# A change to a kernel

A Trainium2 kernel in Tile for eight cores. Each change is traced through the code before it is run; then its result is given, and at the end why.

## The inputs

From the reference program:

~~~python
kernel_name = 'mk_conv_attn_hybrid_d2_conv_nchw128_04632b'
def setup_float32(seed: int = 0):
    np.random.seed(seed)
    _w = jnp.asarray
    def _rec_inputs():
        import jax
        import jax.numpy as jnp
        _gk = jax.random.key(0)
        x = -0.0005207 + 1.001 * jax.random.normal(jax.random.fold_in(_gk, 1), (4, 128, 64, 64), jnp.float32)
        return x
    x = _rec_inputs()
    def _L0_conv_setup():
        import jax, jax.numpy as jnp
        import numpy as np
        B, C, H, W = (4, 128, 64, 64)
        MEDIA_C = 64
        key = jax.random.key(0)
        ks = jax.random.split(key, 5)
        return {'x': jax.random.normal(ks[0], (B, C, H, W), dtype=jnp.float32), 'wq': jax.random.normal(ks[1], (MEDIA_C, C), dtype=jnp.float32) * (1.0 / np.sqrt(C)), 'wk': jax.random.normal(ks[2], (MEDIA_C, C), dtype=jnp.float32) * (1.0 / np.sqrt(C)), 'wv': jax.random.normal(ks[3], (MEDIA_C, C), dtype=jnp.float32) * (1.0 / np.sqrt(C)), 'wo': jax.random.normal(ks[4], (C, MEDIA_C), dtype=jnp.float32) * (1.0 / np.sqrt(MEDIA_C))}
    _L0_conv_all = _L0_conv_setup()
    _L0_conv_in = {k: v for k, v in _L0_conv_all.items() if k in ('wq', 'wk', 'wv', 'wo', )}
    del _L0_conv_all
    def _L1_attn_setup():
        import jax, jax.numpy as jnp
        import numpy as np
        B, T, C = (4, 4096, 128)
        key = jax.random.key(0)
        k1, k2, k3, k4 = jax.random.split(key, 4)
        x = jax.random.normal(k1, (B, T, C), dtype=jnp.float32)
        Wq = jax.random.normal(k2, (C, C), dtype=jnp.float32) * C ** (-0.5)
        Wk = jax.random.normal(k3, (C, C), dtype=jnp.float32) * C ** (-0.5)
        Wv = jax.random.normal(k4, (C, C), dtype=jnp.float32) * C ** (-0.5)
        return {'x': x, 'Wq': Wq, 'Wk': Wk, 'Wv': Wv}
    _L1_attn_all = _L1_attn_setup()
    _L1_attn_in = {k: v for k, v in _L1_attn_all.items() if k in ('Wq', 'Wk', 'Wv', )}
    del _L1_attn_all
    def _L1_ffn_setup():
        import jax, jax.numpy as jnp
        import numpy as np
        BN_EPS = 1e-05
        key = jax.random.key(0)
        k1, k2, k3 = jax.random.split(key, 3)
        B, T, I, H = (64, 2048, 128, 128)
        x = jax.random.normal(k1, (B, T, I), dtype=jnp.float32)
        W = jax.random.normal(k2, (H, I), dtype=jnp.float32) * (1.0 / np.sqrt(I))
        V = jnp.linalg.qr(jax.random.normal(k3, (H, H), dtype=jnp.float32))[0]
        gamma = jnp.ones((H,), dtype=jnp.float32)
        beta = jnp.zeros((H,), dtype=jnp.float32)
        return {'x': x, 'W': W, 'V': V, 'gamma': gamma, 'beta': beta}
    _L1_ffn_all = _L1_ffn_setup()
    _L1_ffn_in = {k: v for k, v in _L1_ffn_all.items() if k in ('W', 'V', 'gamma', 'beta', )}
    del _L1_ffn_all
    return {
        "x": x,
        "L0_conv_wq": _L0_conv_in["wq"],
        "L0_conv_wk": _L0_conv_in["wk"],
        "L0_conv_wv": _L0_conv_in["wv"],
        "L0_conv_wo": _L0_conv_in["wo"],
        "L1_attn_Wq": _L1_attn_in["Wq"],
        "L1_attn_Wk": _L1_attn_in["Wk"],
        "L1_attn_Wv": _L1_attn_in["Wv"],
        "L1_ffn_W": _L1_ffn_in["W"],
        "L1_ffn_V": _L1_ffn_in["V"],
        "L1_ffn_gamma": _L1_ffn_in["gamma"],
        "L1_ffn_beta": _L1_ffn_in["beta"],
    }
def setup_inputs():
    return {k: jnp.asarray(v).astype(jnp.bfloat16) for k, v in setup_float32(0).items()}
~~~

## The kernel

This version passes the check below. Lines that stand in the diff are not repeated here, as marked.

~~~python
# ... lines 1 to 3 stand in the diff
from concourse.libnrt import (
    PhysicalAddress,
    get_dma_mask_from_physical,
    logical_to_physical_core_id,
)
from concourse.masks import make_identity
BF = mybir.dt.bfloat16
F32 = mybir.dt.float32
ACT = mybir.ActivationFunctionType
ALU = mybir.AluOpType
AX = mybir.AxisListType
ET = mybir.EngineType
# ... lines 16 to 23 stand in the diff
    base = arm.logical - arm.logical % 8
    phys = logical_to_physical_core_id(base + rank, arm.node_id_4, trn_type="TRN2")
    pa = PhysicalAddress.from_phys(phys, arm.pa.node_id)
    mask = get_dma_mask_from_physical(arm.pa.phys, phys)
    return pa.pnc, pa.rid, mask
def kernel(tc: tile.TileContext, ins: dict, outs: list) -> None:
    nc = tc.nc
    x = ins["x"]
    out = outs[0]
    V, S, T, P, Y = nc.vector, nc.scalar, nc.tensor, nc.gpsimd, nc.sync
    groups = [list(range(8))]
# ... lines 35 to 40 stand in the diff
        const = es.enter_context(tc.tile_pool(name="const", bufs=1))
        big = es.enter_context(tc.tile_pool(name="big", bufs=1))
        work = es.enter_context(tc.tile_pool(name="work", bufs=2))
        ppool = es.enter_context(tc.tile_pool(name="pp", bufs=4))
# ... lines 45 to 51 stand in the diff
        xa = big.tile([128, 4096], BF, name="xa")
        xr = x[:, :, :, :].rearrange("b c (s p hh) w -> b p c s (hh w)", p=2, hh=2)
        xf = x[:, :, :, :].rearrange("b c h w -> b c (h w)")
        def load_own(q):
            Y.dma_start(
                out=xo[:, 4 * q : 4 * q + 4, :],
                in_=xr[bass.ds(bat, 1), bass.ds(par, 1), :, 4 * q : 4 * q + 4, :],
            )
        def load_all(a, b):
            Y.dma_start(out=xa[:, a:b], in_=xf[bass.ds(bat, 1), :, a:b])
# ... lines 62 to 68 stand in the diff
            load_own(q)
        Wq = const.tile([128, 128], BF, name="Wq")
        Wk = const.tile([128, 128], BF, name="Wk")
        Wv = const.tile([128, 128], BF, name="Wv")
        Wf = const.tile([128, 128], BF, name="Wf")
        Vf = const.tile([128, 128], BF, name="Vf")
        gam = const.tile([128, 1], BF, name="gam")
        bet = const.tile([128, 1], BF, name="bet")
        ident = const.tile([128, 128], BF, name="ident")
        identf = const.tile([128, 128], F32, name="identf")
        make_identity(nc, ident[:])
        make_identity(nc, identf[:])
# ... lines 81 to 89 stand in the diff
        P.dma_start(out=Wf[:], in_=ins["L1_ffn_W"][:, :])
# ... lines 91 to 113 stand in the diff
        G2 = big.tile([128, 2048], BF, name="G2")
        t1 = big.tile([128, 16, 128], F32, name="t1")
        own = [big.tile([128, PAY], BF, name=f"own{q}") for q in range(4)]
# ... lines 117 to 153 stand in the diff
                    jb = 8 * g + k
# ... lines 155 to 166 stand in the diff
                tr_w(WkT[:], Wk[:], 128, 128)
                ps = psM.tile([128, 128], F32, name="m")
                T.matmul(ps[:], lhsT=WqT[:], rhs=WkT[:], start=True, stop=True)
# ... lines 170 to 364 stand in the diff
                                   op0=ALU.add, op1=ALU.subtract)
# ... lines 366 to 419 stand in the diff
~~~

## The check

Each version is built for the chip and then run in the instruction-level simulator with its race detector on. The run must end, and the outputs must be finite and agree with the reference within bounds. A version can fail by a data race, a semaphore race, a deadlock, NaN or inf, wrong values, a read of memory that it has not written, or a refusal by the build. The simulator fills memory that was never written with NaN and refuses most reads of bytes that still belong to an earlier tile. Tile gives a tile its slot at its first write; tiles of one tag take their slots in the order in which the code first writes them, while other ready work may be reordered; a deadlock over slots is found when the kernel is built.

## Change 1, to the kernel above

~~~diff
--- before.py
+++ after.py
@@ -1,3 +1,4 @@
+import numpy as np
 import concourse.bass as bass
 import concourse.tile as tile
 from concourse import mybir
@@ -16,8 +17,8 @@
 WARM = 12
 CH = 4
 SHIFT0 = 16.0
-NEG = -1.0e30
 PAY = 512 + 4 * 129
+LAG = 2
 def input_shard_spec():
     return {}
 def _target(arm, rank):
@@ -35,6 +36,10 @@
     pid = Y.partition_id()
     par = Y.snap(pid % 2)
     bat = Y.snap(pid // 2)
+    vpid = V.partition_id()
+    vpar = V.snap(vpid % 2)
+    vnot = V.snap((vpid + 1) % 2)
+    vhalf = V.snap((vpid % 2) * 2)
     from contextlib import ExitStack
     es = ExitStack()
     with es:
@@ -45,7 +50,7 @@
         wk = const.tile([64, 128], BF, name="wk")
         wq = const.tile([64, 128], BF, name="wq")
         wv = const.tile([64, 128], BF, name="wv")
-        wo = const.tile([128, 64], BF, name="wo")
+        wo = const.tile([128, 128], BF, name="wo")
         S.dma_start(out=wk[:], in_=ins["L0_conv_wk"][:, :])
         S.dma_start(out=wq[:], in_=ins["L0_conv_wq"][:, :])
         xo = big.tile([128, 16, 128], BF, name="xo")
@@ -62,7 +67,8 @@
         load_own(0)
         load_all(0, 1024)
         S.dma_start(out=wv[:], in_=ins["L0_conv_wv"][:, :])
-        S.dma_start(out=wo[:], in_=ins["L0_conv_wo"][:, :])
+        S.dma_start(out=wo[:, 0:64], in_=ins["L0_conv_wo"][:, :])
+        V.memset(wo[:, 64:128], 0.0)
         load_all(1024, 2560)
         load_all(2560, 4096)
         for q in range(1, 4):
@@ -81,9 +87,8 @@
         parf = const.tile([128, 1], F32, name="parf")
         pidx = const.tile([128, 1], mybir.dt.int32, name="pidx")
         mown = const.tile([128, 128], BF, name="mown")
-        moth = const.tile([128, 128], BF, name="moth")
         mhalf = const.tile([128, 4], F32, name="mhalf")
-        ones8 = const.tile([8, 1], F32, name="ones8")
+        sel = const.tile([16, 2], F32, name="sel")
         P.dma_start(out=Wq[:], in_=ins["L1_attn_Wq"][:, :])
         P.dma_start(out=Wk[:], in_=ins["L1_attn_Wk"][:, :])
         P.dma_start(out=Wv[:], in_=ins["L1_attn_Wv"][:, :])
@@ -91,23 +96,19 @@
         P.dma_start(out=Vf[:], in_=ins["L1_ffn_V"][:, :])
         P.dma_start(out=gam[:], in_=ins["L1_ffn_gamma"][:].rearrange("(p o) -> p o", o=1))
         P.dma_start(out=bet[:], in_=ins["L1_ffn_beta"][:].rearrange("(p o) -> p o", o=1))
-        P.memset(mown[:], 0.0)
+        P.memset(mown[:], 1.0)
         P.affine_select(
-            out=mown[:], in_=mown[:], compare_op=ALU.is_ge, fill=NEG, base=0,
+            out=mown[:], in_=mown[:], compare_op=ALU.is_ge, fill=0.0, base=0,
             pattern=[[1, 128]], channel_multiplier=-1,
         )
         V.memset(mhalf[:], -0.5)
-        V.memset(ones8[:], 1.0 / 8.0)
-        import numpy as np
+        tabs = nc.inline_tensor(np.tile(np.eye(2, dtype=np.float32) / 8.0, (8, 1)), name="seltab")
+        Y.dma_start(out=sel[:], in_=tabs[:, :])
         tab = nc.inline_tensor(
             np.repeat(np.array([[0.0], [1.0]], dtype=np.float32), 128, axis=0).reshape(2, 128, 1),
             name="partab",
         )
         Y.dma_start(out=parf[:], in_=tab[bass.ds(par, 1), :, :])
-        moth_f = const.tile([128, 1], F32, name="moth_f")
-        V.tensor_scalar(out=moth_f[:], in0=parf[:], scalar1=-NEG, scalar2=NEG, op0=ALU.mult, op1=ALU.add)
-        V.memset(moth[:], 1.0)
-        V.tensor_scalar(out=moth[:], in0=moth[:], scalar1=moth_f[:], scalar2=None, op0=ALU.mult)
         v1 = big.tile([128, 32, 65], BF, name="v1")
         V.memset(v1[:, :, 64:65], 1.0)
         G = big.tile([128, 2048], BF, name="G")
@@ -117,37 +118,39 @@
         oth = [big.tile([128, PAY], BF, name=f"oth{q}") for q in range(4)]
         for q in range(4):
             P.memset(own[q][:, 512:].rearrange("p (b d) -> p b d", d=129)[:, :, 128:129], 1.0)
-        t2T = big.tile([128, 16, 128], BF, name="t2T")
-        wx = big.tile([128, 16, WARM + 128], BF, name="wx")
-        ys = big.tile([128, 16, 128], BF, name="ys")
-        st6 = big.tile([128, 4, 6], F32, name="st6")
-        rows = big.tile([8, 256], F32, name="rows")
-        halo_o = big.tile([128, 16, WARM], BF, name="halo_o")
-        halo_i = big.tile([128, 17, WARM], BF, name="halo_i")
+        agp = [big.tile([128, 4, 128], BF, name=f"agp{q}") for q in range(2)]
+        for q in range(2):
+            P.memset(agp[q][:, :, 64:128], 0.0)
+        sto = big.tile([128, 4, 2, 2, 256], BF, name="sto")
+        stx = big.tile([128, 2, 2, 2, 256], BF, name="stx")
+        wxn = big.tile([128, WARM + 2048], BF, name="wxn")
+        t2n = big.tile([128, 2048], BF, name="t2n")
+        ys = big.tile([128, 2048], BF, name="ys")
+        st6 = big.tile([128, 8, 6], F32, name="st6")
+        rows = big.tile([16, 128], F32, name="rows")
         Dall = big.tile([128, 32], F32, name="Dall")
-        gath = big.tile([128, 8, 2048], BF, name="gath")
-        outc = big.tile([128, 2048], BF, name="outc")
-        V.memset(halo_i[:], 0.0)
+        gat = [big.tile([128, 8, 512], BF, name=f"gat{g}") for g in range(4)]
+        outc = [big.tile([128, 512], BF, name=f"outc{g}") for g in range(4)]
+        coll = es.enter_context(
+            tc.collective(
+                replica_groups=groups,
+                shared_outs=[o[:] for o in oth] + [rows[:], stx[:]] + [g[:] for g in gat],
+                sems=10,
+            )
+        )
         with (
             tc.psum_pool(name="psS", bufs=2) as psS,
             tc.psum_pool(name="psA", bufs=1) as psA,
             tc.psum_pool(name="psM", bufs=2) as psM,
         ):
-            at_ps = psM.tile([128, 128], F32, name="m")
-            T.matmul(at_ps[:], lhsT=wk[:], rhs=wq[:], start=True, stop=True)
-            AT = const.tile([128, 128], BF, name="AT")
-            V.tensor_copy(out=AT[:], in_=at_ps[:])
             def g_chunk(q):
                 ps = psM.tile([128, 512], F32, name="m")
                 T.matmul(ps[:], lhsT=AT[:], rhs=xo[:, 4 * q : 4 * q + 4, :], start=True, stop=True)
                 V.tensor_copy(out=G[:, 512 * q : 512 * q + 512], in_=ps[:])
-            g_chunk(0)
             def tr_w(dst, src, rows, cols):
                 ps = psM.tile([128, 128], F32, name="m")
                 T.matmul(ps[:cols, :rows], lhsT=src, rhs=ident[:rows, :rows], start=True, stop=True)
                 V.tensor_copy(out=dst, in_=ps[:cols, :rows])
-            wvT = const.tile([128, 64], BF, name="wvT")
-            tr_w(wvT[:], wv[:], 64, 128)
             def v_group(g):
                 ps = psM.tile([128, 8, 64], F32, name="m")
                 for k in range(8):
@@ -155,12 +158,14 @@
                     T.matmul(ps[:, k, :], lhsT=xa[:, jb * 128 : jb * 128 + 128], rhs=wvT[:],
                              start=(k == 0), stop=True, skip_group_check=True)
                 V.tensor_copy(out=v1[:, 8 * g : 8 * g + 8, 0:64], in_=ps[:])
-            woT = const.tile([64, 128], BF, name="woT")
+            AT = const.tile([128, 128], BF, name="AT")
+            wvT = const.tile([128, 64], BF, name="wvT")
+            woT = const.tile([128, 128], BF, name="woT")
             A2T = const.tile([128, 128], BF, name="A2T")
             WfT = const.tile([128, 128], BF, name="WfT")
             VfT = const.tile([128, 128], BF, name="VfT")
             def late_weights():
-                tr_w(woT[:], wo[:], 128, 64)
+                tr_w(woT[:], wo[:], 128, 128)
                 WqT = work.tile([128, 128], BF, name="WqT")
                 WkT = work.tile([128, 128], BF, name="WkT")
                 tr_w(WqT[:], Wq[:], 128, 128)
@@ -170,195 +175,241 @@
                 V.tensor_copy(out=A2T[:], in_=ps[:])
                 tr_w(WfT[:], Wf[:], 128, 128)
                 tr_w(VfT[:], Vf[:], 128, 128)
-            def transp4(src, dst, ps_name="m", rows=128):
-                ps = psM.tile([128, 512], F32, name=ps_name)
-                for k in range(4):
-                    T.matmul(ps[:rows, 128 * k : 128 * k + 128], lhsT=src[:, k, :], rhs=ident[:],
+            def transp(src, dst, nb):
+                ps = psM.tile([128, 512], F32, name="m")
+                for k in range(nb):
+                    T.matmul(ps[:, 128 * k : 128 * k + 128], lhsT=src[:, k, :], rhs=ident[:],
                              start=(k == 0), stop=True, skip_group_check=True)
-                V.tensor_copy(out=dst, in_=ps[:rows, :])
-            def layernorm(src, dst):
+                V.tensor_copy(out=dst, in_=ps[:, : 128 * nb])
+            def layernorm(src, dst, nb):
                 s6 = work.tile([128, 4, 6], F32, name="s6")
                 mv = work.tile([128, 4, 2], F32, name="mv")
-                for k in range(4):
+                for k in range(nb):
                     V.bn_stats(out=s6[:, k, :], in_=src[:, k, :])
-                for k in range(4):
+                for k in range(nb):
                     V.bn_aggr(out=mv[:, k, :], in_=s6[:, k, :])
                 ve = work.tile([128, 4], F32, name="ve")
-                V.tensor_scalar(out=ve[:], in0=mv[:, :, 1], scalar1=1e-5, scalar2=None, op0=ALU.add)
+                V.tensor_scalar(out=ve[:, 0:nb], in0=mv[:, 0:nb, 1], scalar1=1e-5, scalar2=None, op0=ALU.add)
                 rs = work.tile([128, 4], F32, name="rs")
-                P.tensor_tensor(out=rs[:], in0=ve[:], in1=mhalf[:], op=ALU.pow)
-                for k in range(4):
+                P.tensor_tensor(out=rs[:, 0:nb], in0=ve[:, 0:nb], in1=mhalf[:, 0:nb], op=ALU.pow)
+                for k in range(nb):
                     V.tensor_scalar(out=dst[:, k, :], in0=src[:, k, :], scalar1=mv[:, k, 0:1],
                                     scalar2=rs[:, k : k + 1], op0=ALU.subtract, op1=ALU.mult)
             accs = {}
+            now = [0.0]
+            queue = []
+            def later(delay, fn):
+                queue.append((now[0] + delay, fn))
+            def run_due(flush=False):
+                while queue and (flush or queue[0][0] <= now[0]):
+                    queue.pop(0)[1]()
+            def send_own(q):
+                for arm in tc.SwitchCoreId([ET.Pool], n=256):
+                    rank = arm.logical % 8
+                    pnc, rid, mask = _target(arm, rank ^ 1)
+                    coll.remote_dma(oth[q][:], own[q][:], remote_sem=coll.sems[q], pid=pnc,
+                                    routing_id=rid, dma_engine_mask=mask)
+            def wait_own(q):
+                coll.wait_inc(coll.sems[q], 16, acquire=[oth[q][:]])
             def l0_end(q):
                 acc = accs.pop(q)
                 D = Dall[:, 4 * q : 4 * q + 4]
                 V.tensor_copy(out=D, in_=acc[:, :, 64])
                 r = work.tile([128, 4], F32, name="r")
                 V.reciprocal(out=r[:], in_=D)
-                ag = work.tile([128, 4, 64], BF, name="ag")
-                V.tensor_tensor(out=ag[:], in0=acc[:, :, 0:64],
+                ag = agp[q % 2]
+                V.tensor_tensor(out=ag[:, :, 0:64], in0=acc[:, :, 0:64],
                                 in1=r[:].unsqueeze(2).broadcast_to([128, 4, 64]), op=ALU.mult)
-                agT = work.tile([64, 512], BF, name="agT")
-                transp4(ag, agT[:], rows=64)
-                ps = psM.tile([128, 4, 128], F32, name="m")
-                for k in range(4):
-                    T.matmul(ps[:, k, :], lhsT=agT[:, 128 * k : 128 * k + 128], rhs=woT[:],
-                             start=(k == 0), stop=False, skip_group_check=True)
-                    T.matmul(ps[:, k, :], lhsT=xo[:, 4 * q + k, :], rhs=ident[:],
-                             start=False, stop=True, skip_group_check=True)
-                tt = t1[:, 4 * q : 4 * q + 4, :]
-                V.tensor_copy(out=tt, in_=ps[:])
+                agT = work.tile([128, 512], BF, name="agT")
                 n = work.tile([128, 4, 128], BF, name="n")
-                layernorm(tt, n)
-                transp4(n, own[q][:, 0:512])
-                pv = psM.tile([128, 4, 128], F32, name="m")
-                for k in range(4):
-                    T.matmul(pv[:, k, :], lhsT=own[q][:, 128 * k : 128 * k + 128], rhs=Wv[:],
-                             start=(k == 0), stop=True, skip_group_check=True)
-                V.tensor_copy(out=own[q][:, 512:].rearrange("p (b d) -> p b d", d=129)[:, :, 0:128], in_=pv[:])
-                pg = psM.tile([128, 512], F32, name="m")
-                T.matmul(pg[:], lhsT=A2T[:], rhs=own[q][:, 0:512], start=True, stop=True)
-                V.tensor_copy(out=G2[:, 512 * q : 512 * q + 512], in_=pg[:])
-            pend = []
-            def l0_av(q, t, pt):
-                if t == 0:
-                    accs[q] = psA.tile([128, 4, 65], F32, name=f"acc{q % 2}")
-                acc = accs[q]
-                for jj in range(2):
+                def st1():
+                    transp(ag, agT[:], 4)
+                def st2():
+                    ps = psM.tile([128, 4, 128], F32, name="m")
                     for k in range(4):
-                        T.matmul(acc[:, k, :], lhsT=pt[:, jj, 128 * k : 128 * k + 128],
-                                 rhs=v1[:, 2 * t + jj, :],
-                                 start=(t == 0 and jj == 0 and k == 0), stop=(t == 15 and jj == 1),
-                                 skip_group_check=True)
-                if t == 15:
-                    l0_end(q)
+                        T.matmul(ps[:, k, :], lhsT=agT[:, 128 * k : 128 * k + 128], rhs=woT[:],
+                                 start=(k == 0), stop=False, skip_group_check=True)
+                        T.matmul(ps[:, k, :], lhsT=xo[:, 4 * q + k, :], rhs=ident[:],
+                                 start=False, stop=True, skip_group_check=True)
+                    tt = t1[:, 4 * q : 4 * q + 4, :]
+                    V.tensor_copy(out=tt, in_=ps[:])
+                    layernorm(tt, n, 4)
+                def st3():
+                    transp(n, own[q][:, 0:512], 4)
+                def st4():
+                    pv = psM.tile([128, 4, 128], F32, name="m")
+                    for k in range(4):
+                        T.matmul(pv[:, k, :], lhsT=own[q][:, 128 * k : 128 * k + 128], rhs=Wv[:],
+                                 start=(k == 0), stop=True, skip_group_check=True)
+                    V.tensor_copy(out=own[q][:, 512:].rearrange("p (b d) -> p b d", d=129)[:, :, 0:128],
+                                  in_=pv[:])
                     send_own(q)
-            coll = es.enter_context(
-                tc.collective(replica_groups=groups, shared_outs=[o[:] for o in oth] + [rows[:], halo_i[:], gath[:]], sems=7)
-            )
-            def send_own(q):
-                for arm in tc.SwitchCoreId([ET.Pool], n=256):
-                    rank = arm.logical % 8
-                    pnc, rid, mask = _target(arm, rank ^ 1)
-                    coll.remote_dma(oth[q][:], own[q][:], remote_sem=coll.sems[q], pid=pnc,
-                                    routing_id=rid, dma_engine_mask=mask)
-                coll.wait_inc(coll.sems[q], 16, acquire=[oth[q][:]])
-            for q in range(4):
-                for t in range(16):
-                    ps = psS.tile([128, 2, 512], F32, name="s")
+                def st5():
+                    pg = psM.tile([128, 512], F32, name="m")
+                    T.matmul(pg[:], lhsT=A2T[:], rhs=own[q][:, 0:512], start=True, stop=True)
+                    V.tensor_copy(out=G2[:, 512 * q : 512 * q + 512], in_=pg[:])
+                later(1.0, st1)
+                later(2.2, st2)
+                later(6.6, st3)
+                later(7.8, st4)
+                later(8.4, st5)
+            SC = 128.0 ** -0.5
+            def l1_end(q, h):
+                A = accs[q][h]
+                D = Dall[:, 16 + 4 * q + 2 * h : 16 + 4 * q + 2 * h + 2]
+                r = work.tile([128, 2], F32, name="r2")
+                V.reciprocal(out=r[:], in_=A[:, :, 128])
+                t2 = work.tile([128, 2, 128], F32, name="t2")
+                for k in range(2):
+                    V.scalar_tensor_tensor(out=t2[:, k, :], in0=A[:, k, 0:128],
+                                           scalar=r[:, k : k + 1], in1=t1[:, 4 * q + 2 * h + k, :],
+                                           op0=ALU.mult, op1=ALU.add)
+                V.tensor_copy(out=D, in_=A[:, :, 128])
+                n = work.tile([128, 2, 128], BF, name="n2")
+                layernorm(t2, n, 2)
+                t2b = work.tile([128, 2, 128], BF, name="t2b")
+                P.tensor_copy(out=t2b[:], in_=t2[:])
+                nT = work.tile([128, 256], BF, name="nT")
+                def st1():
+                    transp(n, nT[:], 2)
+                def st2():
+                    pw = psM.tile([128, 256], F32, name="m")
+                    T.matmul(pw[:], lhsT=WfT[:], rhs=nT[:], start=True, stop=True)
+                    V.bn_stats(out=st6[:, 2 * q + h, :], in_=pw[:])
+                    V.tensor_copy(out=sto[:, q, h, 0, :], in_=pw[:])
+                def st3():
+                    transp(t2b, sto[:, q, h, 1, :], 2)
+                later(3.2, st1)
+                later(4.2, st2)
+                later(4.8, st3)
+                if q == 2 and h == 1:
+                    later(5.0, exchange_a)
+            def l0_steps():
+                for q in range(4):
+                    for t in range(16):
+                        yield ("0", q, t)
+            def l1_steps():
+                for q in range(4):
+                    for kq in range(q + 1):
+                        for kb in range(4):
+                            yield ("1", q, kq, kb)
+            def emit_s(st):
+                ps = psS.tile([128, 2, 512], F32, name="s")
+                pt = ppool.tile([128, 2, 512], BF, name="pt")
+                if st[0] == "0":
+                    _, q, t = st
                     for jj in range(2):
                         jb = 2 * t + jj
                         T.matmul(ps[:, jj, :], lhsT=xa[:, jb * 128 : jb * 128 + 128],
                                  rhs=G[:, 512 * q : 512 * q + 512], start=True, stop=True)
-                    pt = ppool.tile([128, 2, 512], BF, name="pt")
                     S.activation(out=pt[:], in_=ps[:], func=ACT.Exp, bias=-SHIFT0, scale=1.0)
+                    now[0] += 0.91
                     if q == 0 and t % 4 == 0:
                         v_group(t // 4)
-                    if q == 0 and t == 12:
+                    if q == 0 and t == 10:
                         late_weights()
                     if t == 8 and q < 3:
                         g_chunk(q + 1)
-                    pend.append((q, t, pt))
-                    if len(pend) > 2:
-                        l0_av(*pend.pop(0))
-            for a in pend:
-                l0_av(*a)
-            pend.clear()
-            SC = 128.0 ** -0.5
-            def l1_end(q):
-                A = accs.pop(q)
-                D = Dall[:, 16 + 4 * q : 16 + 4 * q + 4]
-                for h in range(2):
-                    V.tensor_copy(out=D[:, 2 * h : 2 * h + 2], in_=A[h][:, :, 128])
-                r = work.tile([128, 4], F32, name="r")
-                V.reciprocal(out=r[:], in_=D)
-                t2 = work.tile([128, 4, 128], F32, name="t2")
-                for k in range(4):
-                    V.scalar_tensor_tensor(out=t2[:, k, :], in0=A[k // 2][:, k % 2, 0:128],
-                                           scalar=r[:, k : k + 1], in1=t1[:, 4 * q + k, :],
-                                           op0=ALU.mult, op1=ALU.add)
-                t2b = work.tile([128, 4, 128], BF, name="t2b")
-                P.tensor_copy(out=t2b[:], in_=t2[:])
-                n = work.tile([128, 4, 128], BF, name="n")
-                layernorm(t2, n)
-                nT = work.tile([128, 512], BF, name="nT")
-                transp4(n, nT[:])
-                pw = psM.tile([128, 4, 128], F32, name="m")
-                T.matmul(pw[:], lhsT=WfT[:], rhs=nT[:], start=True, stop=True)
-                V.bn_stats(out=st6[:, q, :], in_=pw[:].rearrange("p a b -> p (a b)"))
-                V.tensor_copy(out=wx[:, 4 * q : 4 * q + 4, WARM:], in_=pw[:])
-                P.tensor_copy(out=halo_o[:, 4 * q : 4 * q + 4, :], in_=wx[:, 4 * q : 4 * q + 4, 128:])
-                transp4(t2b, t2T[:, 4 * q : 4 * q + 4, :])
-            def l1_av(q, src, sb, d, pt, first, last):
-                if first:
-                    accs[q] = [psA.tile([128, 2, 129], F32, name=f"acc{h}") for h in range(2)]
-                A = accs[q]
-                for jj, (kt, kb) in enumerate(sb):
-                    for k in range(d, 4):
-                        T.matmul(A[k // 2][:, k % 2, :], lhsT=pt[:, jj, 128 * k : 128 * k + 128],
-                                 rhs=kt[:, 512 + 129 * kb : 512 + 129 * kb + 129],
-                                 start=(first and jj == 0 and k % 2 == 0), stop=last,
-                                 skip_group_check=True)
-                if last:
-                    l1_end(q)
-            for q in range(4):
-                steps = []
-                for kq in range(q + 1):
-                    for kb in range(4):
-                        d = kb if kq == q else 0
-                        steps.append((kq, kb, d, kq == q))
-                for si, (kq, kb, d, diag) in enumerate(steps):
-                    ps = psS.tile([128, 2, 512], F32, name="s")
-                    sb = []
+                else:
+                    _, q, kq, kb = st
+                    diag = kq == q
+                    d = kb if diag else 0
                     for jj, kt in enumerate((own[kq], oth[kq])):
                         T.matmul(ps[:, jj, 128 * d :], lhsT=kt[:, 128 * kb : 128 * kb + 128],
                                  rhs=G2[:, 512 * q + 128 * d : 512 * q + 512], start=True, stop=True)
-                        if diag:
-                            T.matmul(ps[:, jj, 128 * d : 128 * d + 128], lhsT=ident[:],
-                                     rhs=(mown if jj == 0 else moth)[:], start=False, stop=True,
-                                     skip_group_check=True)
-                        sb.append((kt, kb))
-                    pt = ppool.tile([128, 2, 512], BF, name="pt")
                     S.activation(out=pt[:, :, 128 * d :], in_=ps[:, :, 128 * d :], func=ACT.Exp,
                                  bias=0.0, scale=SC)
-                    pend.append((q, None, sb, d, pt, si == 0, si == len(steps) - 1))
-                    if len(pend) > 2:
-                        l1_av(*pend.pop(0))
-            for a in pend:
-                l1_av(*a)
-            pend.clear()
+                    if diag:
+                        blk = pt[:, 0, 128 * d : 128 * d + 128]
+                        V.tensor_tensor(out=blk, in0=blk, in1=mown[:], op=ALU.mult)
+                        blk = pt[:, 1, 128 * d : 128 * d + 128]
+                        V.tensor_scalar(out=blk, in0=blk, scalar1=parf[:], scalar2=None, op0=ALU.mult)
+                    now[0] += 1.08 * (4 - d) / 4
+                return pt
+            def emit_av(st, pt):
+                if st[0] == "0":
+                    _, q, t = st
+                    if t == 0:
+                        accs[q] = psA.tile([128, 4, 65], F32, name=f"acc{q % 2}")
+                    acc = accs[q]
+                    for jj in range(2):
+                        for k in range(4):
+                            T.matmul(acc[:, k, :], lhsT=pt[:, jj, 128 * k : 128 * k + 128],
+                                     rhs=v1[:, 2 * t + jj, :],
+                                     start=(t == 0 and jj == 0 and k == 0), stop=(t == 15 and jj == 1),
+                                     skip_group_check=True)
+                    if t == 15:
+                        l0_end(q)
+                else:
+                    _, q, kq, kb = st
+                    diag = kq == q
+                    d = kb if diag else 0
+                    first = kq == 0 and kb == 0
+                    if first:
+                        accs[q] = [psA.tile([128, 2, 129], F32, name=f"acc{h}") for h in range(2)]
+                    A = accs[q]
+                    for h in range(2):
+                        for jj, kt in enumerate((own[kq], oth[kq])):
+                            for k in range(max(d, 2 * h), 2 * h + 2):
+                                T.matmul(A[h][:, k % 2, :], lhsT=pt[:, jj, 128 * k : 128 * k + 128],
+                                         rhs=kt[:, 512 + 129 * kb : 512 + 129 * kb + 129],
+                                         start=(first and jj == 0 and k % 2 == 0),
+                                         stop=(diag and kb == 2 * h + 1 and jj == 1),
+                                         skip_group_check=True)
+                        if diag and kb == 2 * h + 1:
+                            l1_end(q, h)
+            def exchange_a():
+                for arm in tc.SwitchCoreId([ET.Pool], n=256):
+                    rank = arm.logical % 8
+                    pnc, rid, mask = _target(arm, rank ^ 1)
+                    pairs = [(0, 2)] if rank % 2 == 0 else [(0, 0), (1, 1)]
+                    for dst, src in pairs:
+                        coll.remote_dma(stx[:, dst], sto[:, src], remote_sem=coll.sems[5], pid=pnc,
+                                        routing_id=rid, dma_engine_mask=mask)
+            seq = list(l0_steps()) + list(l1_steps())
+            pend = []
+            with tc.manual_schedule(engines={ET.PE, ET.Activation}):
+                at_ps = psM.tile([128, 128], F32, name="m")
+                T.matmul(at_ps[:], lhsT=wk[:], rhs=wq[:], start=True, stop=True)
+                V.tensor_copy(out=AT[:], in_=at_ps[:])
+                g_chunk(0)
+                tr_w(wvT[:], wv[:], 64, 128)
+                for st in seq:
+                    if st[0] == "1" and st[2] == 0 and st[3] == 0:
+                        wait_own(st[1])
+                    pt = emit_s(st)
+                    pend.append((st, pt))
+                    if len(pend) > LAG:
+                        emit_av(*pend.pop(0))
+                    run_due()
+                for a in pend:
+                    emit_av(*a)
+                pend.clear()
+                run_due(flush=True)
             S.preload_act_table(ACT.Sigmoid)
-            mv = work.tile([128, 2], F32, name="bmv")
-            V.bn_aggr(out=mv[:], in_=st6[:].rearrange("p a b -> p (a b)"))
             stt = work.tile([128, 2], F32, name="stt")
-            V.tensor_copy(out=stt[:, 0:1], in_=mv[:, 0:1])
-            V.scalar_tensor_tensor(out=stt[:, 1:2], in0=mv[:, 0:1], scalar=mv[:, 0:1], in1=mv[:, 1:2],
+            V.bn_aggr(out=stt[:], in_=st6[:].rearrange("p a b -> p (a b)"))
+            V.scalar_tensor_tensor(out=stt[:, 1:2], in0=stt[:, 0:1], scalar=stt[:, 0:1], in1=stt[:, 1:2],
                                    op0=ALU.mult, op1=ALU.add)
-            row_ps = psM.tile([1, 2, 128], F32, name="m")
-            for k in range(2):
-                T.matmul(row_ps[:, k, :], lhsT=stt[:, k : k + 1], rhs=identf[:], start=(k == 0), stop=True,
-                         skip_group_check=True)
-            row = work.tile([1, 256], F32, name="row")
-            V.tensor_copy(out=row[:], in_=row_ps[:].rearrange("p a b -> p (a b)"))
+            row_ps = psM.tile([2, 128], F32, name="m")
+            T.matmul(row_ps[:], lhsT=stt[:], rhs=identf[:], start=True, stop=True)
+            row = work.tile([2, 128], F32, name="row")
+            V.tensor_copy(out=row[:], in_=row_ps[:])
             coll.remote_dma_broadcast_einops(rows[:], row[:], remote_sem=coll.sems[4],
                                              repeat="R p c -> S (R p) c")
+            coll.wait_inc(coll.sems[4], 16, acquire=[rows[:]])
             for arm in tc.SwitchCoreId([ET.Pool], n=256):
                 rank = arm.logical % 8
-                pnc, rid, mask = _target(arm, rank ^ 1)
-                o = rank % 2
-                coll.remote_dma(halo_i[:, o : o + 16, :], halo_o[:], remote_sem=coll.sems[5], pid=pnc,
-                                routing_id=rid, dma_engine_mask=mask)
-            coll.wait_inc(coll.sems[4], 16, acquire=[rows[:]])
-            coll.wait_inc(coll.sems[5], 16, acquire=[halo_i[:]])
+                if rank % 2 == 0:
+                    pnc, rid, mask = _target(arm, rank ^ 1)
+                    coll.remote_dma(stx[:, 1], sto[:, 3], remote_sem=coll.sems[5], pid=pnc,
+                                    routing_id=rid, dma_engine_mask=mask)
+                coll.wait_inc(coll.sems[5], 32, acquire=[stx[:]])
             st_ps = psM.tile([128, 2], F32, name="m")
-            for k in range(2):
-                T.matmul(st_ps[:, k : k + 1], lhsT=rows[:, 128 * k : 128 * k + 128], rhs=ones8[:],
-                         start=(k == 0), stop=True, skip_group_check=True)
+            T.matmul(st_ps[:], lhsT=rows[:], rhs=sel[:], start=True, stop=True)
             statv = work.tile([128, 2], F32, name="statv")
+            nm2 = work.tile([128, 1], F32, name="nm2")
             V.tensor_copy(out=statv[:], in_=st_ps[:])
-            nm2 = work.tile([128, 1], F32, name="nm2")
             V.tensor_tensor(out=nm2[:], in0=statv[:, 0:1], in1=statv[:, 0:1], op=ALU.mult)
             ve = work.tile([128, 1], F32, name="bve")
             V.scalar_tensor_tensor(out=ve[:], in0=statv[:, 1:2], scalar=1e-5, in1=nm2[:],
@@ -366,54 +417,74 @@
             bs = work.tile([128, 2], F32, name="bs")
             P.tensor_tensor(out=bs[:, 0:1], in0=ve[:], in1=mhalf[:, 0:1], op=ALU.pow)
             V.tensor_tensor(out=bs[:, 0:1], in0=bs[:, 0:1], in1=gam[:], op=ALU.mult)
-            V.tensor_tensor(out=nm2[:], in0=statv[:, 0:1], in1=bs[:, 0:1], op=ALU.mult)
-            V.tensor_tensor(out=bs[:, 1:2], in0=bet[:], in1=nm2[:], op=ALU.subtract)
-            V.tensor_scalar(out=wx[:, :, WARM:], in0=wx[:, :, WARM:], scalar1=bs[:, 0:1],
-                            scalar2=bs[:, 1:2], op0=ALU.mult, op1=ALU.add)
-            V.tensor_scalar(out=wx[:, :, 0:WARM], in0=halo_i[:, 0:16, :], scalar1=bs[:, 0:1],
-                            scalar2=bs[:, 1:2], op0=ALU.mult, op1=ALU.add)
+            V.scalar_tensor_tensor(out=bs[:, 1:2], in0=statv[:, 0:1], scalar=bs[:, 0:1], in1=bet[:],
+                                   op0=ALU.mult, op1=ALU.subtract)
             big0 = work.tile([128, 1], F32, name="big0")
             V.tensor_scalar(out=big0[:], in0=parf[:], scalar1=30000.0, scalar2=-30000.0,
                             op0=ALU.mult, op1=ALU.add)
-            V.tensor_scalar(out=wx[:, 0, 0:WARM], in0=wx[:, 0, 0:WARM], scalar1=parf[:],
+            def place(g, w, dst):
+                dv = dst.rearrange("p (s two t) -> p two s t", two=2, t=128)
+                ov = sto[:].rearrange("p q h w (s t) -> p q h w s t", t=128)
+                xv = stx[:].rearrange("p q h w (s t) -> p q h w s t", t=128)
+                return (
+                    (dv[:, bass.ds(vpar, 1)], ov[:, bass.ds(vhalf + g // 2, 1), g % 2, w]),
+                    (dv[:, bass.ds(vnot, 1)], xv[:, g // 2 : g // 2 + 1, g % 2, w]),
+                )
+            def norm(dst, src):
+                V.tensor_scalar(out=dst, in0=src, scalar1=bs[:, 0:1], scalar2=bs[:, 1:2],
+                                op0=ALU.mult, op1=ALU.subtract)
+            norm(wxn[:, 0:WARM], sto[:, 1, 1, 0, 256 - WARM :])
+            V.tensor_scalar(out=wxn[:, 0:WARM], in0=wxn[:, 0:WARM], scalar1=parf[:],
                             scalar2=big0[:], op0=ALU.mult, op1=ALU.add)
-        NC = 128 // CH
+            for g in range(4):
+                for dst, src in place(g, 0, wxn[:, WARM + 512 * g : WARM + 512 * g + 512]):
+                    norm(dst, src)
+            for g in range(4):
+                for dst, src in place(g, 1, t2n[:, 512 * g : 512 * g + 512]):
+                    V.tensor_copy(out=dst, in_=src)
+        NL = 512 // CH
         NG = 4
         with (
             tc.psum_pool(name="psR", bufs=2) as psR,
             tc.tile_pool(name="yp", bufs=3) as yp,
         ):
             def lanes(tl, g, off):
-                return tl[:, 4 * g : 4 * g + 4, off : off + (NC - 1) * CH + 1 : CH]
+                a = 512 * g + off
+                return tl[:, a : a + (NL - 1) * CH + 1 : CH]
             prev = [None] * NG
             for k in range(WARM + CH):
                 for g in range(NG):
                     if k < WARM:
-                        yt = yp.tile([128, 4, NC], BF, name=f"y{g}")
+                        yt = yp.tile([128, NL], BF, name=f"y{g}")
                         dst = yt[:]
                     else:
                         dst = lanes(ys, g, k - WARM)
                     if k == 0:
-                        S.activation(out=dst, in_=lanes(wx, g, 0), func=ACT.Sigmoid)
+                        S.activation(out=dst, in_=lanes(wxn, g, 0), func=ACT.Sigmoid)
                     else:
-                        ps = psR.tile([128, 4, NC], F32, name=f"r{g}")
-                        T.matmul(ps[:], lhsT=ident[:], rhs=lanes(wx, g, k), start=True, stop=False)
+                        ps = psR.tile([128, NL], F32, name=f"r{g}")
+                        T.matmul(ps[:], lhsT=ident[:], rhs=lanes(wxn, g, k), start=True, stop=False)
                         T.matmul(ps[:], lhsT=VfT[:], rhs=prev[g], start=False, stop=True)
                         S.activation(out=dst, in_=ps[:], func=ACT.Sigmoid)
                     prev[g] = dst
             for g in range(NG):
-                V.tensor_tensor(out=outc[:, 512 * g : 512 * g + 512],
-                                in0=ys[:, 4 * g : 4 * g + 4, :].rearrange("p a b -> p (a b)"),
-                                in1=t2T[:, 4 * g : 4 * g + 4, :].rearrange("p a b -> p (a b)"), op=ALU.add)
+                V.tensor_tensor(out=outc[g][:], in0=ys[:, 512 * g : 512 * g + 512],
+                                in1=t2n[:, 512 * g : 512 * g + 512], op=ALU.add)
         for arm in tc.SwitchCoreId([ET.Pool], n=256):
             rank = arm.logical % 8
-            pnc, rid, mask = _target(arm, 0)
-            coll.remote_dma(gath[:, rank, :], outc[:], remote_sem=coll.sems[6], pid=pnc,
-                            routing_id=rid, dma_engine_mask=mask)
-            if rank == 0:
-                coll.wait_inc(coll.sems[6], 96, acquire=[gath[:]])
-        orr = out[:, :, :, :].rearrange("b c (s p hh) w -> b c p s (hh w)", p=2, hh=2)
+            for g in range(4):
+                if rank != 0:
+                    pnc, rid, mask = _target(arm, 0)
+                    coll.remote_dma(gat[g][:, rank, :], outc[g][:], remote_sem=coll.sems[6 + g], pid=pnc,
+                                    routing_id=rid, dma_engine_mask=mask)
+                else:
+                    coll.wait_inc(coll.sems[6 + g], 80, acquire=[gat[g][:]])
+        orr = out[:, :, :, :].rearrange("b c h w -> b c (h w)").rearrange("b c (f n) -> c b f n", f=2)
         with tc.If(pid == 0):
-            for r in range(8):
-                Y.dma_start(out=orr[r // 2, :, r % 2, :, :],
-                            in_=gath[:, r, :].rearrange("p (s t) -> p s t", t=128))
+            for g in range(4):
+                c0, c1 = 512 * g, 512 * g + 512
+                Y.dma_start(out=orr[:, 0, 0, c0:c1], in_=outc[g][:])
+            for g in range(4):
+                c0, c1 = 512 * g, 512 * g + 512
+                Y.dma_start(out=orr[:, :, 1, c0:c1], in_=gat[g][:, 1:8:2, :])
+                Y.dma_start(out=orr[:, 1:4, 0, c0:c1], in_=gat[g][:, 2:8:2, :])
~~~

### Trace

1. Hunks in order.
 - `LAG`, `np`, V registers `vpar`/`vnot`/`vhalf`. `wo` padded to 128 columns. `mown` becomes 0/1, `moth` goes, `sel` [16,2] replaces `ones8`.
 - Buffers: new `agp`, `sto`, `stx`, `wxn`, `t2n`, four `gat` and `outc`; `rows` becomes [16,128]; the collective opens earlier with 10 semaphores.
 - L0/L1 become one sequence with deferred stages in `manual_schedule` of PE and Activation.
 - Halo exchange becomes a half exchange on `sems[5]`.
 - Scan input is rebuilt by `place`; the gather uses `sems[6..9]`; the output pattern changes.

2. Padding. `V.memset(wo[:, 64:128], 0.0)` and the DMA to `wo[:, 0:64]` fill disjoint columns. `P.memset(agp[q][:, :, 64:128], 0.0)` fills what `transp(ag, agT[:], 4)` reads beyond the 64 columns written. K is then 128, with zeros on both sides. All bytes have writers.

3. Does the mask survive? `affine_select` keeps query minus key >= 0, otherwise 0; the exponential is multiplied by it. For the peer block, `parf` is 0 on an even core (peer block 2s+1 lies ahead) and 1 on an odd core. The old `moth` gave -1e30 and 0 likewise. Columns below `128 * d` are not read, because k starts at `max(d, 2 * h)`.

4. PSUM groups. `psS` takes 2x4 KiB = 4 banks, `acc0` and `acc1` 2, `psM` 2: 8 in all. In L1, q=1, first step: for h=0, `start` is true at jj=0, k=0; k=1 finds its bits clear and overwrites; jj=1 adds. For h=1 the start is at k=2 in the other bank. The Trainium skill's PSUM page says that `first_mm` clears the bank's bits on the written quadrants, so k=2h must come first, and it does. Region k=2h gets no `stop=True`, but that page says `last_mm` has no effect. `l1_end(q, 0)` comes at kb=1; later kb reach only `A[1]`, a different bank.

5. Are deferred results traced before use? Let T be the L1 start. `l0_end(3)` is popped on L1 step 1, at T+1.89; its stages are due at 2.89, 4.09, 8.49, 9.69, 10.29. q=3 begins at 2.7+7.02+11.34 = T+21.06, so `own[3]`, `G2` and `send_own(3)` precede `wait_own(3)`. Earlier q have at least 14.56 per L0 pass against 8.4. These hold.

6. The queue is FIFO: can L1 stages be trapped behind `l0_end(3)` until `work` slots run out? `l1_end(0,0)` comes at T+2.7 and `l1_end(0,1)` at T+4.86; their `st1` stand behind st5 (10.29). `l1_end(1,0)` comes on step 11 at T+9.72, writing a third `n2` and `t2b` with two slots each, before the first `n2` has been transposed in trace order. So the V write waits for PE's `transp(n, ...)` of (0,0), traced on step 12 at T+10.8.
 Does PE need anything from the blocked writes first? In between it runs the h=1 matmuls of step 9 into `acc1`, st4 (`own[3]` transposed part), scores of step 12, AV of step 10 into `acc1`, and st5. None reads `n2` or `t2b` of (1,0). The next `acc0` is first written on step 14, and its release needs the `t2` writes and the D copy, which need the `t2` of (0,0), already consumable. Pool's waiting `t2b` copy depends on st3 of (0,0), also on step 12; `send_own(3)` behind it is not needed by step 12. There is no cycle. `n2` of (1,1) is traced on step 13, after both earlier readers.

7. `exchange_a` is queued at 5.0 behind st3 (4.8) of (2,1). FIFO order puts every writer of `sto[:, 2]`, and of 0 and 1, before it. `sto[:, 3]` is sent after the flush.

8. `sems[5]`. An even core receives `(0, 0), (1, 1)` from its odd peer: 2x16 = 32. An odd core receives `(0, 2)` and later `stx[:, 1]` from `sto[:, 3]`: 32. Both equal `wait_inc(coll.sems[5], 32)`. The late send stands behind the `sems[4]` wait, which needs only broadcasts already issued by each core; no cross-core cycle.

9. Statistics. `st6` has 8 groups of 256, all equal. `stt` becomes mean and var+mean². `row` is [2,128]; the pattern `(R p)` gives 16 rows; `sel` is eye(2)/8 repeated 8 times, so `st_ps` is the eight-core average. `bs[:,1]` = mean*scale - beta, and `norm` subtracts it. Signs agree.

10. `place`. Core parity p owns global blocks 2s+p; half p takes s = 8p to 8p+7, so q = 2p and 2p+1. For g=0: own source `vhalf + 0`, h=0, two blocks into slot `two = vpar`. For g=3: q = vhalf+1, h=1, blocks s=6,7 of the half. `stx[:, g // 2]` goes to `vnot`. Shapes are [128,1,2,128] on both sides, and the maximum q is 3. The registers belong to V, the engine that uses them.

11. Halo and scan. For an odd core the token before its half ends global block 15, s=7 on itself: `sto[:, 1, 1, 0, 244:]`. An even core gets 0*x-30000, sigmoid 0. The last lane index is 1536+15+508 = 2059, and `wxn` has 2060 columns. Output k=12..15 fills `ys` columns 4i..4i+3 completely.

12. Gather count. Seven senders with wait 80, against eight and 96 before. A pair transfer counts 16, as `sems[q]` shows. If three near cores count 16 and four farther ones 8, the sum is 48+32 = 80, and self with 16 gives 96. The difference is the removed self-send, so the two constants agree. The mask helper is not shown, so the split is inferred.

13. Output. Core 2b+f holds half f of batch b. `gat[g][:, 1:8:2, :]` is [128,4,512] for f=1; `2:8:2` is three batches for f=0; batch 0 half 0 comes from `outc[g]`. Slot 0 of `gat` is never read.

14. Space: `gat` 32 KiB replaces the same size of `gath`; the total is near 140 KiB of about 208.

15. Forecast: no fault found. The riskiest access is the third `n2`/`t2b` slot behind the FIFO queue, closed by `run_due()` on step 12, ahead of any PE dependence on it. Residual risk lies in the order of Pool waits and sends and in the gather count.

Verdict before the run: it passes the check (chance of passing: 75 in 100).

### Result

The version passed the check.

## Why change 1 passed

A near version read memory that it had not written, or went out of bounds:

~~~text
concourse.bass_interp.WorkerFailure: Worker process crashed during simulation: 1 (exit code 1), 5 (exit code 1)
Worker 1 raised RuntimeError: Attempt to read data for sbuf tensor sto_183 (id: 39) accessed memory that's partially uninitialized
(The other workers' errors are in this exception's `raised`, and on stderr.)
~~~

From that version to this one:

~~~diff
--- before.py
+++ after.py
@@ -283,4 +283,6 @@
                 later(4.2, st2)
                 later(4.8, st3)
+                if q == 2 and h == 1:
+                    later(5.0, exchange_a)
             def l0_steps():
                 for q in range(4):
@@ -376,6 +378,4 @@
                     if st[0] == "1" and st[2] == 0 and st[3] == 0:
                         wait_own(st[1])
-                    if st == ("1", 3, 1, 0):
-                        exchange_a()
                     pt = emit_s(st)
                     pend.append((st, pt))
~~~

The easiest place to break is the early half exchange, which sends `sto[:, 2]` while its writers are still deferred. With T the start of L1, `l1_end(2, 1)` is traced at T+23.22. Its `st2` and `st3`, which write `sto[:, 2, 1]`, are due at T+27.42 and T+28.02. The passing code queues `later(5.0, exchange_a)` right after them. `run_due` pops only from the front, so the send is traced after every writer of `sto[:, 0]`, `sto[:, 1]` and `sto[:, 2]`, and Tile orders it behind them.

The near version called `exchange_a()` at `st == ("1", 3, 1, 0)`, when `now` was T+25.38. There `sto[:, 2, 1]` had no write traced, and `st3` of `l1_end(2, 0)`, due at T+25.86, had not run either. A read traced before its write has nothing to wait for. That fits "accessed memory that's partially uninitialized" on `sto_183`.

The message names no slice. It names workers 1 and 5, that is cores 0 and 4, and in the printed arms the even ranks read `sto[:, 2]`. The rule comes from the code's queue and Tile's dependence on trace order.

On a chip. No chip run of this version is shown, and a pass in the simulator leaves that open.

The trace in hindsight. The forecast was right. Step 7 decided it: FIFO order behind `st3` of (2,1) is exactly what the near version lacked.

Step 8 is false in "The late send stands behind the `sems[4]` wait": `wait_inc` by default executes nothing and holds no engine; later accesses to `rows` wait. Its sums of 32 are right.

Step 12's split into three senders of 16 and four of 8 is a guess resting on the unprinted mask helper. The pass shows that 80 is accepted, not the split.

The pass also settles the slot question of step 6, whose times recount correctly, and the residual doubt of step 15 about Pool order. Step 15's "Pool waits" repeats the error of step 8: these waits are only declarations and do not run on Pool, and no send traced after them in this kernel reads a buffer that they acquire, so they hold no send there.

To carry over. When stages are deferred through a queue, check that each send of their output is traced after the last deferred writer, by the queue's own order and not at a fixed loop step; recount the due times against the step that triggers it.
